# A change to a kernel

A Trainium2 kernel in raw Bass. Each change is traced through the code before it is run; then its result is given, and at the end why.

## The inputs

From the reference program:

~~~python
kernel_name = 'mk_gnn_resnorm_d2_gnn_r8_5ea9e6'
~~~

The reference program's inputs, by name, type and shape:

~~~text
x: float32 [12500, 64]
src: int32 [400000]
dst: int32 [400000]
L0_gnn_W: float32 [64, 128]
L0_gnn_b: float32 [64]
L0_gnn_gamma: float32 [64]
L0_gnn_beta: float32 [64]
L1_gnn_Ws1: float32 [64, 64]
L1_gnn_Wd1: float32 [64, 64]
L1_gnn_as1: float32 [2, 32]
L1_gnn_ad1: float32 [2, 32]
L1_gnn_b1: float32 [64]
L1_gnn_Ws2: float32 [64, 64]
L1_gnn_Wd2: float32 [64, 64]
L1_gnn_as2: float32 [2, 32]
L1_gnn_ad2: float32 [2, 32]
L1_gnn_b2: float32 [64]
L1_gnn_Ws3: float32 [64, 64]
L1_gnn_Wd3: float32 [64, 64]
L1_gnn_as3: float32 [2, 32]
L1_gnn_ad3: float32 [2, 32]
L1_gnn_b3: float32 [64]
~~~

## The kernel

This version passes the check below. Parts that the changes do not touch are left out, as marked.

~~~python
from contextlib import ExitStack
import numpy as np
import concourse.bass as bass
from concourse import mybir
P = 128
N, E, C, H, CH = 12500, 400000, 64, 2, 32
EPP = E // P
J = 25
SLOTS = 5
ITER = EPP // (J * SLOTS)
JI = J * SLOTS
CHUNKS = EPP // J
NPP = 98
NPAD = NPP * P
LASTN = N - (P - 1) * NPP
GN = 7
GROUPS = NPP // GN
PAIRS = GROUPS // 2
ROW = C + 4
SW = H * (CH + 1)
# ... lines 21 to 26 stand in the diff
BN_EPS, LN_EPS = 1e-5, 1e-5
# ... lines 28 to 34 stand in the diff
        def sb(name, shape, dt=f32):
            return ctx.enter_context(nc.sbuf_tensor(name, shape, dt))
        def ps(name, shape):
            return ctx.enter_context(nc.psum_tensor(name, shape, f32))
        def sem(name):
            return ctx.enter_context(nc.semaphore(name))
        def dram(name, shape, dt=f32):
            return nc.dram_tensor(name, shape, dt, kind="Internal").ap()
        table = dram("table", (NPAD, ROW))
        dst_term = dram("dst_term", (NPAD, C))
        sums = dram("sums", (E, ROW))
# ... lines 46 to 56 stand in the diff
        F = sb("F", [P, SW * J1])
        S = sb("S", [P, SW * J1])
        stage_rows = sb("stage_rows", [P, J, ROW])
        ein = sb("ein", [P, C * J])
        z = sb("z", [P, C * J])
        z2 = sb("z2", [P, C * J])
        run_max = sb("run_max", [P, H, J1])
        logit0 = sb("logit0", [P, H, J])
        logit = sb("logit", [P, H, J])
        exps = sb("exps", [P, 2, H, J])
# ... lines 67 to 72 stand in the diff
        mean = sb("mean", [P, GN])
        var = sb("var", [P, GN])
        hT = sb("hT", [C, GN * P])
        tstage = sb("tstage", [P, 2, GN * ROW])
        astage = sb("astage", [P, 2, GN * C])
        end_ids = sb("end_ids", [P, NPP + 2 * GN], i32)
        start_ids = sb("start_ids", [P, NPP], i32)
        end_ring = sb("end_ring", [P, 2, GN], i32)
        start_ring = sb("start_ring", [P, 2, GN], i32)
        has = sb("has", [P, NPP])
        first_ids = sb("first_ids", [P, 1], i32)
        patch_ids = sb("patch_ids", [P, 1], i32)
        first_rows = sb("first_rows", [P, ROW])
# ... lines 86 to 92 stand in the diff
        adb = sb("adb", [C, LAYERS, C])
        wcat = sb("wcat", [C, LAYERS, ROW])
        wl = sb("wl", [C, ROW])
        biasb = sb("biasb", [P, LAYERS, C])
        b0b = sb("b0b", [P, C])
        gammab = sb("gammab", [P, C])
# ... lines 99 to 101 left out
        bn = sb("bn", [P, 2, C])
        bn_s = sb("bn_s", [P, C])
        bn_t = sb("bn_t", [P, C])
        prev_i = sb("prev_i", [P, 1], i32)
# ... lines 106 to 123 stand in the diff
        sum_row = sb("sum_row", [SW, P + 1])
        tail_row = sb("tail_row", [SW, 2, P])
        patch = sb("patch", [P, ROW])
        pmax = sb("pmax", [P, 3, SW])
# ... lines 128 to 140 stand in the diff
        stage2 = rows[:, 3 * CW:3 * CW + J * ROW].rearrange("p (j r) -> p j r", r=ROW)
        in2 = rows[:, 3 * CW + J * ROW:3 * CW + J * ROW + C * J]
        conv_in, conv_u = (ein[:, :], in2), (z[:, :], z2[:, :])
        conv_x, conv_f, conv_s = (X[:, :], X2), (F[:, :], F2), (S[:, :], S2)
        conv_st = (stage_rows[:, :, :], stage2)
        X4 = X[:, :].rearrange("p (h c j) -> p h c j", h=H, j=J1)
        F4 = F[:, :].rearrange("p (h c j) -> p h c j", h=H, j=J1)
        S3 = S[:, :].rearrange("p (c j) -> p c j", j=J1)
        X3 = X[:, :].rearrange("p (c j) -> p c j", j=J1)
        F3 = F[:, :].rearrange("p (c j) -> p c j", j=J1)
        z3 = z[:, :].rearrange("p (c j) -> p c j", j=J)
        z23 = z2[:, :].rearrange("p (c j) -> p c j", j=J)
        ein_jc = ein[:, :].rearrange("p (j c) -> p j c", c=C)
        node4 = [node_rows[:, k, :].rearrange("p (n r) -> p n r", r=ROW) for k in range(2)]
# ... lines 155 to 171 stand in the diff
        conv_gathered = [sem(f"conv_gathered{k}") for k in range(SLOTS)]
        gat_gathered = [sem(f"gat_gathered{k}") for k in range(SLOTS)]
        ein_loaded, msgs_stored = sem("ein_loaded"), sem("msgs_stored")
# ... lines 175 to 179 left out
        nodes_fetched = [sem(f"nodes_fetched{k}") for k in range(2)]
        patch_gathered, patch_scattered = sem("patch_gathered"), sem("patch_scattered")
        out_stored = sem("out_stored")
# ... lines 183 to 191 stand in the diff
        h_ready, h_T, hT_ready, projected, staged = (
            sem(n) for n in ("h_ready", "h_T", "hT_ready", "projected", "staged"))
        stage_free = [sem(f"stage_free{k}") for k in range(2)]
# ... lines 195 to 209 left out
        x_p = x[0:(P - 1) * NPP, :].rearrange("(p i) c -> p i c", i=NPP)
        out_p = out[0:(P - 1) * NPP, :].rearrange("(p i) c -> p i c", i=NPP)
        PARTS = ((0, 112), (112, P - 1))
        table_p = table.rearrange("(p i) r -> p i r", i=NPP)
        dterm_p = dst_term.rearrange("(p i) r -> p i r", i=NPP)
        sums_p = sums.rearrange("(p j) r -> p j r", j=EPP)
# ... lines 216 to 222 stand in the diff
            def held(s, v):
                sp.wait_ge(s, v)
                sp.sem_inc(sp_turn, 1)
            sp.dma_start(dst_i, dst_p).then_inc(in_dst, 16)
# ... lines 227 to 234 stand in the diff
            sp.dma_start(w0[:, :], W0).then_inc(in_w0, 16)
            for t, v in ((b0b, b0), (gammab, gamma), (betab, beta)):
                sp.dma_start(t[:, :], v.partition_broadcast(P)).then_inc(in_w0, 16)
            sp.dma_start(src_ids[:, 0:EPP], src.rearrange("(p j) -> p j", j=EPP)).then_inc(in_src, 16)
            sp.dma_start(src_ids[:, EPP:EPP + JI], src.rearrange("(p j) -> p j", j=EPP)[:, 0:JI]).then_inc(in_src, 16)
# ... lines 240 to 250 left out
            def write_table(stage, h0):
                with sp.Fori(0, PAIRS) as it:
                    for k in range(2):
                        held(staged, 2 * (h0 + it) + k + 2)
                        sp.dma_start(table_p[:, bass.ds((2 * it + k) * GN, GN), :], tst[k]).then_inc(table_written[k], 16)
                        if stage == 0:
                            sp.dma_start(dterm_p[:, bass.ds((2 * it + k) * GN, GN), :], ast[k]).then_inc(table_written[k], 16)
                    for k in range(2):
                        done = h0 + it + 1
                        held(table_written[k], 32 * (it + 1) if stage == 0 else 16 * (done + PAIRS))
                        if stage > 0:
                            held(starts_scattered[k], 16 * GN * (done - PAIRS))
                        sp.sem_inc(stage_free[k], 1)
            write_table(0, 0)
            def load_terms(it, k):
                sp.dma_start(ast[k], dterm_p[:, bass.ds((2 * it + k) * GN, GN), :]).then_inc(terms_loaded[k], 16)
            for k in range(2):
                load_terms(0, k)
            with sp.Fori(1, PAIRS) as it:
                for k in range(2):
                    held(terms_scattered[k], 16 * GN * it)
# ... lines 272 to 277 left out
            with sp.Fori(0, CHUNKS) as c:
                held(ein_free, c + 1)
                sp.dma_start(ein[:, :], convd_p[:, bass.ds(c * (J * C), J * C)]).then_inc(ein_loaded, 16)
                held(z_ready, c + 1)
                sp.dma_start(msgs[bass.ds(c, 1), :, :].rearrange("a p n -> (a p) n"), z[:, :]).then_inc(msgs_stored, 16)
                held(msgs_stored, 16 * (c + 1))
                sp.sem_inc(z_free, 1)
            def load_msgs(c, k):
                sp.dma_start(conv_in[k], msgs[bass.ds(c, 1), :, :].rearrange("a p n -> (a p) n")).then_inc(msgs_loaded[k], 16)
            def store_sums(K, row0, k):
                held(rows_staged, K + 3)
                sp.dma_start(sums_p[:, bass.ds(row0, J), :], conv_st[k]).then_inc(sums_stored[k], 16)
            def sums_are_stored(k, uses):
# ... lines 291 to 300 stand in the diff
            conv_step(0, 0, True)
            with sp.Fori(0, CHUNKS // 2 - 1) as it:
                conv_step(2 * it + 1, 1, True)
# ... lines 304 to 311 left out
            def gat_layer(L):
                write_table(1, (L + 1) * PAIRS)
                held(firsts_gathered, 16 * (L + 2))
                with nc.allow_non_contiguous_dma(reason="two values per partition"):
                    sp.dma_start(gatd_p[:, 0:1, :].rearrange("p a r -> p (a r)"), first_rows[:, C + 2:ROW]).then_inc(firsts_written, 16)
                held(firsts_written, 16 * (L + 2))
                with sp.Fori(0, ITER) as it:
                    held(alpha_free, L * ITER + it + 1)
                    sp.dma_start(alpha_raw[:, :, :], gatd_p[:, bass.ds(it * JI, JI), :]).then_inc(alpha_loaded, 16)
                    for b in range(SLOTS):
                        K = (L + 1) * CHUNKS + it * SLOTS + b
                        store_sums(K, it * JI + b * J, 0)
# ... lines 324 to 326 left out
            half = NPP // 2
            for n, (a, b) in enumerate(((0, half), (half, NPP))):
                sp.wait_ge(out_ready, (n + 1) * GROUPS // 2)
                for lo, hi in PARTS:
                    sp.dma_start(out_p[lo:hi, a:b, :], feats[lo:hi, a:b, :]).then_inc(out_stored, 16)
                e = min(b, LASTN)
                sp.dma_start(out[(P - 1) * NPP + a:(P - 1) * NPP + e, :].rearrange("(a i) c -> a i c", a=1),
                             feats[P - 1:P, a:e, :]).then_inc(out_stored, 16)
            sp.wait_ge(out_stored, 96)
        @block.gpsimd
        def _(pool):
            def at(col):
                return bass.IndirectOffsetOnAxis(ap=col, axis=0)
            def gather(out_, table_, col):
                return pool.indirect_dma_start(out=out_, out_offset=None, in_=table_, in_offset=at(col))
            def scatter(table_, col, in_):
# ... lines 343 to 371 stand in the diff
                for n in range(GN):
                    scatter(target, start_ring[:, k, n:n + 1], values[:, n, :]).then_inc(scattered[k], 16)
            def table_done(uses):
                for k in range(2):
                    pool.wait_ge(stage_free[k], uses + 1)
                pool.sem_inc(pool_turn, 1)
            def gather_firsts(source, width):
                gather(first_rows[:, 0:width], source, first_ids[:, 0:1]).then_inc(firsts_gathered, 16)
            def edge_turn(gathered, K0, it, fills=()):
                for b in range(SLOTS):
                    pool.wait_ge(slot_ready, K0 + it * SLOTS + b + 1)
                    pool.sem_inc(pool_turn, 1)
                    for j in range(J):
                        gather(slot_rows[:, b, j, :], table, ring_ids[:, b * J + j:b * J + j + 1])\
                            .then_inc(gathered[b], 16)
                    for n in fills[b::SLOTS]:
                        zero_fill(n)
            def complete_first_rows(t):
                pool.wait_ge(sums_free, (t + 1) * CHUNKS + 2)
                pool.sem_inc(pool_turn, 1)
                gather(patch[:, :], sums, patch_ids[:, 0:1]).then_inc(patch_gathered, 16)
                pool.wait_ge(patch_ready, t + 1)
                pool.sem_inc(pool_turn, 1)
                scatter(sums, patch_ids[:, 0:1], patch[:, :]).then_inc(patch_scattered, 16)
                pool.wait_ge(patch_scattered, 16 * (t + 1))
                pool.sem_inc(pool_turn, 1)
            def fetch_nodes(t, it, k):
                pool.wait_ge(node_ids, t * (GROUPS + 2) + 2 * it + k + 1)
                pool.sem_inc(pool_turn, 1)
                for n in range(GN):
                    gather(node4[k][:, n, :], sums, end_ring[:, k, n:n + 1]).then_inc(nodes_fetched[k], 16)
# ... lines 403 to 409 stand in the diff
                    pool.wait_ge(terms_loaded[k], 16 * (it + 1))
                    pool.sem_inc(pool_turn, 1)
                    pool.wait_ge(starts_ready, 2 * it + k + 1)
                    pool.sem_inc(pool_turn, 1)
                    scatter_starts(k, conv_dst, ast[k], terms_scattered)
            with pool.Fori(1, ITER) as it:
                edge_turn(conv_gathered, 0, it)
            def shift(c, k, n):
                pool.wait_ge(msgs_loaded[k], 16 * (n + 1))
                pool.sem_inc(pool_turn, 1)
                pool.wait_ge(conv_u_free, c + 1)
                pool.tensor_tensor(conv_u[k].rearrange("p (c j) -> p c j", j=J),
                                   conv_in[k].rearrange("p (c j) -> p c j", j=J),
                                   bn_t[:, :, None].to_broadcast([P, C, J]), ALU.add).then_inc(shifted, 1)
# ... lines 424 to 428 left out
            with pool.Fori(0, LAYERS) as L:
                complete_first_rows(L)
                def scatter_alphas(it, k):
                    pool.wait_ge(staged, (L + 1) * GROUPS + 2 * it + k + 2)
                    pool.sem_inc(pool_turn, 1)
                    scatter_starts(k, gat_dst, tst[k][:, :, C + 2:ROW], starts_scattered)
# ... lines 435 to 443 left out
                gather_firsts(table, ROW)
                with pool.Fori(0, ITER) as it:
                    edge_turn(gat_gathered, (L + 1) * CHUNKS, it)
# ... lines 447 to 451 left out
        def _(act):
            def held(s, v):
                act.wait_ge(s, v)
                act.sem_inc(act_turn, 1)
            act.sem_inc(staged, 1)
            act.sem_inc(ein_free, 1)
            act.sem_inc(rows_staged, 2)
            act.wait_ge(in_x, 48)
            def project(stage, h0):
# ... lines 461 to 482 stand in the diff
            def tails(t):
                act.wait_ge(tail_in, 2 * t + 1)
# ... lines 485 to 490 stand in the diff
                nc.scalar.copy(start_ring[:, k, :], start_ids[:, k * GN:(k + 1) * GN]).then_inc(starts_ready, 1)
            with act.Fori(1, PAIRS) as it:
                for k in range(2):
                    held(terms_scattered[k], 16 * GN * it)
                    nc.scalar.copy(start_ring[:, k, :], start_ids[:, bass.ds((2 * it + k) * GN, GN)]).then_inc(starts_ready, 1)
            with act.Fori(0, CHUNKS) as c:
                act.wait_ge(ein_loaded, 16 * (c + 1))
                act.sem_inc(act_turn, 1)
                held(X_free, c + 1)
                nc.scalar.copy(F3[:, 0:C, 1:J1], keep[:, None, bass.ds(c * J, J)].to_broadcast([P, C, J]))
                nc.scalar.copy(X3[:, 0:C, 1:J1], ein_jc.rearrange("p j c -> p c j")).then_inc(X_ready, 1)
# ... lines 502 to 504 left out
            def decay(c, k):
                held(conv_sum, c + 1)
                nc.scalar.copy(conv_f[k].rearrange("p (c j) -> p c j", j=J1)[:, :, 1:J1],
                               keep[:, None, bass.ds(c * J, J)].to_broadcast([P, SW, J])).then_inc(conv_F, 1)
            def stage_sums(c, k):
# ... lines 510 to 512 left out
                nc.scalar.copy(conv_st[k][:, :, 0:SW],
# ... lines 514 to 521 left out
            def gat_pass(L):
                with act.Fori(0, ITER) as it:
                    for b in range(SLOTS):
                        K = L * CHUNKS + it * SLOTS + b
                        act.wait_ge(exps_in, K + 1)
                        for h in range(H):
                            nc.scalar.activation(F4[:, h, :, 1:J1],
                                                 exps[:, 0, h, None, :].to_broadcast([P, CH + 1, J]), ACT.Exp)
# ... lines 530 to 533 left out
                        nc.scalar.copy(stage_rows[:, :, SW:ROW], run_max[:, :, 1:J1].rearrange("p h j -> p j h"))
                        nc.scalar.copy(stage_rows[:, :, 0:SW], S3[:, :, 1:J1].rearrange("p c j -> p j c")).then_inc(rows_staged, 1)
# ... lines 536 to 546 left out
        def _(pe):
            pe.wait_ge(in_w0, 64)
            pe.wait_ge(consts_ready, 1)
# ... lines 550 to 566 stand in the diff
                        last.then_inc(h_T, 1)
                        pe.wait_ge(staged, q + 1)
                        pe.sem_inc(pe_turn, 1)
                        pe.wait_ge(hT_ready, q + 1)
# ... lines 571 to 578 stand in the diff
                pe.sem_inc(pe_turn, 1)
                for k in range(2):
                    last = nc.tensor.transpose(pR[0:SW, k * P:(k + 1) * P], ends[:, k, :], ident[:, :])
                last.then_inc(ends_T, 1)
                pe.wait_ge(carry_ready, t + 1)
                pe.sem_inc(pe_turn, 1)
                nc.tensor.transpose(pB[:, 0:SW], sum_row[:, 0:P], ident[0:SW, 0:SW])
                nc.tensor.transpose(pB[:, P:P + SW], max_row[:, 0:P], ident[0:SW, 0:SW]).then_inc(carry_T, 1)
            project(0, 0)
            pe.wait_ge(stat_ready, 1)
            nc.tensor.matmul(pS[:, 0:2 * C], ones[:, :], stat[:, :, :].rearrange("p a c -> p (a c)"),
# ... lines 590 to 595 left out
        def _(dve):
            v = nc.vector
            def bc(ap, shape):
                return ap.to_broadcast(shape)
# ... lines 600 to 621 stand in the diff
            dve.drain()
            v.tensor_tensor(flags[:, 3:4], flags[:, 0:1], flags[:, 1:2], ALU.mult)
            v.tensor_scalar(reset[:, :], keep[:, :], BIG, BIG, ALU.mult, ALU.subtract)
            v.tensor_copy(flags[:, 5:6], edge0[:, :])
            dve.drain()
            v.scalar_tensor_tensor(flags[:, 4:5], flags[:, 2:3], -1.0, flags[:, 5:6], ALU.add, ALU.add)
            v.tensor_scalar(flags[:, 3:4], flags[:, 3:4], BIG, BIG, ALU.mult, ALU.subtract)
# ... lines 629 to 699 stand in the diff
            v.tensor_scalar(tmp_none[:, :], query[:, 1:NPP + 1], float(E), None, ALU.add)
            dve.drain()
            v.memset(end_ids[:, NPP:NPP + 2 * GN], 0.0)
            v.tensor_copy(end_ids[:, 0:NPP], tmp_end[:, :])
            v.tensor_tensor(tmp_start[:, :], count[:, 0:NPP], tmp_none[:, :], ALU.subtract)
            dve.drain()
            v.tensor_tensor(tmp_start[:, :], tmp_start[:, :], has[:, :], ALU.mult)
            dve.drain()
            v.tensor_tensor(tmp_start[:, :], tmp_start[:, :], tmp_none[:, :], ALU.add)
            dve.drain()
            v.tensor_copy(start_ids[:, :], tmp_start[:, :]).then_inc(ids_ready, 1)
            dve.wait_ge(flag_T, 1)
            v.tensor_copy(reset_row[:, :], pR[0:SW, 0:P])
            dve.wait_ge(in_w, 16 * 5 * LAYERS)
            v.tensor_tensor(asb[:, :, :], ws[:, :, :], asb[:, :, :], ALU.mult)
            v.tensor_tensor(adb[:, :, :], wd[:, :, :], adb[:, :, :], ALU.mult)
            v.tensor_copy(wcat[:, :, 0:C], ws[:, :, :])
            dve.drain()
            v.tensor_reduce(wcat[:, :, C:C + 2], asb[:, :, :].rearrange("k l (h c) -> k l h c", h=H), AX, ALU.add)
            v.tensor_reduce(wcat[:, :, C + 2:ROW], adb[:, :, :].rearrange("k l (h c) -> k l h c", h=H), AX, ALU.add)
            for buf in (X, F, S, max_row, sum_row):
# ... lines 721 to 725 left out
            with dve.Fori(0, ITER) as it:
                for b in range(SLOTS):
# ... lines 728 to 731 left out
                    v.tensor_tensor_scan(S[:, 0:C * J1], F[:, 0:C * J1], X[:, 0:C * J1], 0.0, ALU.mult, ALU.add)\
                        .then_inc(X_free, 1)
                    dve.drain()
                    dve.wait_ge(conv_gathered[b], ONE_STEP * (it + 1))
                    dve.sem_inc(dve_turn, 1)
                    dve.wait_ge(z_free, c + 1)
                    v.tensor_tensor(z3, S3[:, 0:C, 1:J1], slot_rows[:, b, :, 0:C].rearrange("p j c -> p c j"),
                                    ALU.add).then_inc(z_ready, 1)
                    dve.drain()
                    v.tensor_copy(ring_ids[:, b * J:(b + 1) * J], src_ids[:, bass.ds((it + 1) * JI + b * J, J)])\
                        .then_inc(slot_ready, 1)
                    v.tensor_tensor(z2[:, :], z[:, :], z[:, :], ALU.mult)
                    v.tensor_reduce(part[:, 0, :], z3, AX, ALU.add)
                    dve.drain()
                    v.tensor_reduce(part[:, 1, :], z23, AX, ALU.add)
                    dve.drain()
                    v.tensor_tensor(stat[:, :, :], stat[:, :, :], part[:, :, :], ALU.add)
            dve.drain().then_inc(stat_ready, 1)
            dve.wait_ge(stat_summed, 1)
            v.tensor_scalar(bn[:, :, :].rearrange("p a c -> p (a c)"), pS[:, 0:2 * C], 1.0 / E, None, ALU.mult)
            v.tensor_tensor(b0b[:, :], b0b[:, :], sign[:, :], ALU.mult)
            v.tensor_tensor(gammab[:, :], gammab[:, :], sign[:, :], ALU.mult)
            dve.drain()
            v.tensor_tensor(part[:, 0, :], bn[:, 0, :], bn[:, 0, :], ALU.mult)
            v.tensor_tensor(part[:, 1, :], bn[:, 0, :], b0b[:, :], ALU.add)
            dve.drain()
            v.tensor_tensor(part[:, 0, :], bn[:, 1, :], part[:, 0, :], ALU.subtract)
            v.tensor_tensor(part[:, 1, :], b0b[:, :], part[:, 1, :], ALU.subtract)
            dve.drain()
            v.tensor_scalar(part[:, 0, :], part[:, 0, :], 0.0, BN_EPS, ALU.max, ALU.add)
# ... lines 762 to 765 left out
            v.tensor_tensor(bn_s[:, :], part[:, 0, :], gammab[:, :], ALU.mult)
# ... lines 767 to 782 left out
            def conv_step(c, k):
# ... lines 784 to 789 left out
                for h in range(H):
                    uh = u3[:, h * CH:(h + 1) * CH, :]
                    last = v.scalar_tensor_tensor(x4[:, h, 0:CH, 1:J1], uh, SLOPE0, uh, ALU.mult, ALU.max)
                last.then_inc(conv_u_free, 1)
# ... lines 794 to 797 left out
                v.tensor_tensor_scan(conv_s[k], conv_f[k], xk, 0.0, ALU.mult, ALU.add).then_inc(conv_sum, 1)
# ... lines 799 to 805 left out
            def complete_first_rows(t):
                last_row = stage_rows[:, J - 1, :]
                v.tensor_copy(ends[:, 0, :], last_row[:, 0:SW])
                for h in range(H):
                    last = v.tensor_copy(ends[:, 1, h * (CH + 1):(h + 1) * (CH + 1)],
                                         bc(last_row[:, SW + h:SW + h + 1], [P, CH + 1]))
                last.then_inc(ends_ready, 1)
# ... lines 813 to 818 left out
                v.tensor_tensor(tail_row[:, 0, :], tail_row[:, 0, :], max_row[:, 1:P + 1], ALU.subtract).then_inc(tail_in, 1)
# ... lines 820 to 834 left out
                v.tensor_tensor(pexp[:, 1, :], pmax[:, 1, :], pmax[:, 2, :], ALU.subtract).then_inc(tail_in, 1)
# ... lines 836 to 839 left out
                v.tensor_tensor(patch[:, 0:SW], pexp[:, 0, :], pexp[:, 1, :], ALU.add).then_inc(patch_ready, 1)
            def put_ids(g, k):
                v.tensor_copy(end_ring[:, k, :], end_ids[:, bass.ds(g * GN, GN)]).then_inc(node_ids, 1)
            def node_means(t, it, k, q):
# ... lines 844 to 852 left out
                if q is not None:
                    dve.wait_ge(h_T, q + 1)
# ... lines 855 to 859 left out
            def layer_norm(g, i, target):
                mine = feats[:, bass.ds(g * GN, GN), :]
# ... lines 862 to 873 left out
                v.tensor_scalar(var[:, :], var[:, :], 1.0 / C, LN_EPS, ALU.mult, ALU.add).then_inc(var_ready, 1)
# ... lines 875 to 879 left out
            def gat_pass(L):
                with dve.Fori(0, ITER) as it:
                    dve.drain()
                    dve.wait_ge(alpha_loaded, 16 * (L * ITER + it + 1))
                    v.tensor_copy(alpha_e[:, :, 0:1], alpha_e[:, :, JI:JI + 1])
                    dve.drain()
                    for h in range(H):
                        last = v.tensor_tensor_scan(alpha_e[:, h, 1:JI + 1], keep[:, bass.ds(it * JI, JI)],
                                                    alpha_raw[:, :, h], alpha_e[:, h, 0:1], ALU.mult, ALU.add)
                    last.then_inc(alpha_free, 1)
                    dve.drain()
                    for b in range(SLOTS):
                        K = L * CHUNKS + it * SLOTS + b
                        dve.wait_ge(gat_gathered[b], ONE_STEP * (L * ITER + it + 1))
# ... lines 894 to 918 left out
                        v.tensor_tensor_scan(S[:, :], F[:, :], X[:, :], 0.0, ALU.mult, ALU.add).then_inc(gat_sum, 1)
# ... lines 920 to 931 left out
            def after_conv(it, k):
# ... lines 933 to 938 left out
                v.tensor_copy(feats[:, bass.ds((2 * it + k) * GN, GN), :], hg[:, :, :]).then_inc(h_ready, 1)
# ... lines 940 to 943 left out
            with dve.Fori(1, LAYERS) as L:
# ... lines 945 to 948 left out
                def after_gat(it, k):
# ... lines 950 to 953 left out
                    v.tensor_scalar(hg[:, :, :], hg2[:, :, :], 0.0, None, ALU.max).then_inc(h_ready, 1)
# ... lines 955 to 978 left out
~~~

## The check

Each version is built for the chip and then run in the instruction-level simulator with its race detector on. The run must end, and the outputs must be finite and agree with the reference within bounds. A version can fail by a data race, a semaphore race, a deadlock, NaN or inf, wrong values, a read of memory that it has not written, or a refusal by the build. The simulator fills memory that was never written with NaN and refuses most reads of bytes that still belong to an earlier tile.

## Change 1, to the kernel above

~~~diff
--- before.py
+++ after.py
@@ -21,6 +21,8 @@
 J1 = J + 1
 QB, QS = 11, 3
 QN = QB * QS
+BL = 125
+BPP = EPP // BL
 LAYERS = 3
 BIG = 3.0e38
 TINY = 1.0e-30
@@ -28,7 +30,7 @@
 SLOPE0, SLOPE1 = 0.3, 0.2
 ONE_STEP = J * 16
 def build(nc, x, src, dst, W0, b0, gamma, beta, Ws, Wd, a_s, a_d, bias, out):
-    f32, i32 = mybir.dt.float32, mybir.dt.int32
+    f32, i32, bf16 = mybir.dt.float32, mybir.dt.int32, mybir.dt.bfloat16
     ALU, ACT, AX = mybir.AluOpType, mybir.ActivationFunctionType, mybir.AxisListType.X
     ctx = ExitStack()
     with ctx:
@@ -46,11 +48,10 @@
         conv_dst = dram("conv_dst", (E + NPAD, C))
         gat_dst = dram("gat_dst", (E + NPAD, 2))
         msgs = dram("msgs", (CHUNKS, P, C * J))
-        samples = dram("samples", (P, EPP // J))
         src_ids = sb("src_ids", [P, EPP + JI], i32)
         keep = sb("keep", [P, EPP])
         reset = sb("reset", [P, EPP])
-        feats = sb("feats", [P, NPP, C])
+        feats_pad = sb("feats_pad", [P, (NPP + GN) * C])
         rows = sb("rows", [P, SLOTS * J * ROW])
         ring_ids = sb("ring_ids", [P, JI], i32)
         X = sb("X", [P, SW * J1])
@@ -67,6 +68,7 @@
         alpha_raw = sb("alpha_raw", [P, JI, 2])
         alpha_e = sb("alpha_e", [P, H, JI + 1])
         node_rows = sb("node_rows", [P, 2, GN * ROW])
+        feats = feats_pad[:, 0:NPP * C].rearrange("p (n c) -> p n c", c=C)
         hg = sb("hg", [P, GN, C])
         hg2 = sb("hg2", [P, GN, C])
         rden = sb("rden", [P, GN, H])
@@ -86,7 +88,7 @@
         ident = sb("ident", [P, P])
         ones = sb("ones", [P, P])
         w0 = sb("w0", [C, 2 * C])
-        rhs0 = sb("rhs0", [C, 2 * C])
+        rhs0 = sb("rhs0", [C, ROW + C])
         ws = sb("ws", [C, LAYERS, C])
         wd = sb("wd", [C, LAYERS, C])
         asb = sb("asb", [C, LAYERS, C])
@@ -106,18 +108,22 @@
         flags = sb("flags", [P, 6])
         edge0 = sb("edge0", [P, 1], i32)
         sign = sb("sign", [P, C])
+        places = sb("places", [P, NPP])
         tmp_end, tmp_none, tmp_start = (sb(n, [P, NPP]) for n in ("tmp_end", "tmp_none", "tmp_start"))
         sq = sb("sq", [P, GN, C])
         bias_l = sb("bias_l", [P, C])
-        first_row = sb("first_row", [P, P])
+        tri = sb("tri", [P, P])
+        steps = sb("steps", [P, P])
+        before = sb("before", [P, 1])
+        hist = sb("hist", [P, NPP + 1])
         query = sb("query", [P, NPP + 1 + QN])
         count = sb("count", [P, NPP + 1])
         qi = sb("qi", [P, NPP + 1 + QN], i32)
-        blk = sb("blk", [P, QN])
-        sub = sb("sub", [P, QN])
+        blk = sb("blk", [P, NPP + 1 + QN])
         cnt = sb("cnt", [P, QB])
         blk_i = sb("blk_i", [P, QN], i32)
-        sub_i = sb("sub_i", [P, QN], i32)
+        step_i = sb("step_i", [P, P], i32)
+        owner, within = sb("owner", [P, BPP]), sb("within", [P, BPP])
         reset_row = sb("reset_row", [SW, P])
         ends = sb("ends", [P, 2, SW])
         max_row = sb("max_row", [SW, P + 1])
@@ -128,13 +134,13 @@
         pexp = sb("pexp", [P, 2, SW])
         dst_i = rows[:, 0:EPP].bitcast(i32)
         D = rows[:, EPP:2 * EPP]
-        samp = ein[:, 0:EPP // J]
-        got2 = [rows[:, k * QB * P:(k + 1) * QB * P].rearrange("p (q k) -> p q k", k=P) for k in range(QS)]
-        rest = rows[:, QS * QB * P:]
-        cmp_b = rest[:, 0:QB * P].rearrange("p (q k) -> p q k", k=P)
-        got3 = [rest[:, QB * P + k * QB * J:QB * P + (k + 1) * QB * J].bitcast(i32).rearrange("p (q k) -> p q k", k=J)
-                for k in range(QS)]
-        got3f = z2[:, 0:QB * J].rearrange("p (q k) -> p q k", k=J)
+        got = [rows[:, a:a + QB * BL].bitcast(i32).rearrange("p (q k) -> p q k", k=BL)
+               for a in (0, QB * BL, 2 * EPP)]
+        got_f = X[:, 0:QB * BL].rearrange("p (q k) -> p q k", k=BL)
+        cmp_b = ein[:, 0:QB * BL].rearrange("p (q k) -> p q k", k=BL)
+        hot_p = F[:, :].bitcast(bf16)[:, 0:BPP * P].rearrange("p (t q) -> p t q", q=P)
+        hot_i = S[:, :].bitcast(bf16)[:, 0:BPP * NPP].rearrange("p (t i) -> p t i", i=NPP)
+        wide = ein[:, :], X[:, :]
         slot_rows = rows[:, :].rearrange("p (s j r) -> p s j r", s=SLOTS, r=ROW)
         CW = SW * J1
         X2, F2, S2 = (rows[:, n * CW:(n + 1) * CW] for n in range(3))
@@ -155,17 +161,15 @@
         tst = [tstage[:, k, :].rearrange("p (n r) -> p n r", r=ROW) for k in range(2)]
         ast = [astage[:, k, :].rearrange("p (n r) -> p n r", r=C) for k in range(2)]
         pT = ps("pT", [P, 2, 512])
-        pP = ps("pP", [P, 512])
-        pA = ps("pA", [P, 512])
+        pP = ps("pP", [P, 3, 512])
+        conv_p6 = pP[:, 0:2, 0:3 * (ROW + C)].rearrange("p m (n r) -> p m n r", n=3)
         pR = ps("pR", [P, 512])
         pB = ps("pB", [P, 512])
         pS = ps("pS", [P, 512])
         in_dst, in_prev, in_src, in_x, in_w0, in_w = (
             sem(n) for n in ("in_dst", "in_prev", "in_src", "in_x", "in_w0", "in_w"))
         zero_filled = sem("zero_filled")
-        samples_in = sem("samples_in")
-        searched2 = [sem(f"searched2_{k}") for k in range(QS)]
-        searched3 = [sem(f"searched3_{k}") for k in range(QS)]
+        searched = [sem(f"searched{k}") for k in range(QS)]
         table_written = [sem(f"table_written{k}") for k in range(2)]
         starts_scattered = [sem(f"starts_scattered{k}") for k in range(2)]
         firsts_gathered, firsts_written = sem("firsts_gathered"), sem("firsts_written")
@@ -183,9 +187,9 @@
         zeros_ready, consts_ready, clears_done, conv_ready = (
             sem(n) for n in ("zeros_ready", "consts_ready", "clears_done", "conv_ready"))
         w0_T, w0_ready, wcat_ready = sem("w0_T"), sem("w0_ready"), sem("wcat_ready")
-        dst_ready, firstrow_ready = sem("dst_ready"), sem("firstrow_ready")
-        samples_ready = sem("samples_ready")
-        search2_ready, search3_ready, ids_ready = sem("search2_ready"), sem("search3_ready"), sem("ids_ready")
+        hot_ready, hist_ready, totals_ready, before_ready = (
+            sem(n) for n in ("hot_ready", "hist_ready", "totals_ready", "before_ready"))
+        search_ready, ids_ready = sem("search_ready"), sem("ids_ready")
         flag_ready, flag_T = sem("flag_ready"), sem("flag_T")
         pool_turn = sem("pool_turn")
         sp_turn, act_turn, pe_turn, dve_turn = (sem(n) for n in ("sp_turn", "act_turn", "pe_turn", "dve_turn"))
@@ -216,7 +220,7 @@
         convd_p = conv_dst[0:E, :].rearrange("(p j) r -> p (j r)", j=EPP)
         gatd_p = gat_dst[0:E, :].rearrange("(p j) r -> p j r", j=EPP)
         dst_p = dst.rearrange("(p j) -> p j", j=EPP)
-        dst_blocks = dst.rearrange("(b k) -> b k", k=J)
+        dst_blocks = dst.rearrange("(b k) -> b k", k=BL)
         block = ctx.enter_context(nc.Block())
         @block.sync
         def _(sp):
@@ -227,8 +231,6 @@
             sp.wait_ge(clears_done, 1)
             with nc.allow_non_contiguous_dma(reason="one id per partition"):
                 sp.dma_start(prev_i[1:P, :], dst_p[0:P - 1, EPP - 1:EPP]).then_inc(in_prev, 16)
-            sp.wait_ge(samples_ready, 1)
-            sp.dma_start(samples, samp).then_inc(samples_in, 16)
             for lo, hi in PARTS:
                 sp.dma_start(feats[lo:hi, :, :], x_p[lo:hi, :, :]).then_inc(in_x, 16)
             sp.dma_start(feats[P - 1:P, 0:LASTN, :], x[(P - 1) * NPP:N, :].rearrange("(a i) c -> a i c", a=1)).then_inc(in_x, 16)
@@ -291,10 +293,10 @@
                 held(sums_stored[k], 16 * uses)
                 sp.sem_inc(sums_free, 1)
             def conv_step(c, k, more):
-                store_sums(c, c * J, k)
                 if more:
                     held(shifted, c + 1)
                     load_msgs(c + 2, k)
+                store_sums(c, c * J, k)
             load_msgs(0, 0)
             sp.wait_ge(conv_ready, 1)
             load_msgs(1, 1)
@@ -343,29 +345,26 @@
                 return pool.indirect_dma_start(out=table_, out_offset=at(col), in_=in_, in_offset=None)
             pool.memset(ident[:, :], 0.0)
             pool.iota(qi[:, :], pattern=[[1, NPP + 1 + QN]], base=-1, channel_multiplier=NPP)
+            pool.memset(tri[:, :], 1.0)
+            pool.iota(step_i[:, :], pattern=[[NPP, P]], base=0, channel_multiplier=0)
             pool.iota(edge0[:, :], pattern=[[1, 1]], base=0, channel_multiplier=EPP)
             pool.drain()
             pool.affine_select(out=ident[:, :], in_=ident[:, :], compare_op=ALU.not_equal, fill=1.0, base=0,
-                               pattern=[[-1, P]], channel_multiplier=1).then_inc(consts_ready, 1)
-            pool.wait_ge(samples_in, 16)
+                               pattern=[[-1, P]], channel_multiplier=1)
+            pool.affine_select(out=tri[:, :], in_=tri[:, :], compare_op=ALU.is_gt, fill=0.0, base=0,
+                               pattern=[[1, P]], channel_multiplier=-1).then_inc(consts_ready, 1)
             def zero_fill(n):
                 pool.dma_start(convd_p[:, bass.ds(n * (JI * C), JI * C)].rearrange("p (a n) -> p a n", a=SLOTS),
                                z[:, None, :].to_broadcast([P, SLOTS, J * C])).then_inc(zero_filled, 16)
-            FILLS = 4
+            FILLS = 3
             pool.wait_ge(zeros_ready, 1)
             with pool.Fori(0, (NPP + 1) // QN) as it:
                 for k in range(QS):
-                    pool.wait_ge(search2_ready, it * QS + k + 1)
+                    pool.wait_ge(search_ready, it * QS + k + 1)
                     pool.sem_inc(pool_turn, 1)
                     for q in range(QB):
-                        gather(got2[k][:, q, 0:EPP // J], samples, blk_i[:, k * QB + q:k * QB + q + 1]).then_inc(searched2[k], 16)
-                for k in range(QS):
-                    pool.wait_ge(search3_ready, it * QS + k + 1)
-                    pool.sem_inc(pool_turn, 1)
-                    for q in range(QB):
-                        gather(got3[k][:, q, :], dst_blocks, sub_i[:, k * QB + q:k * QB + q + 1]).then_inc(searched3[k], 16)
-                for n in range(FILLS):
-                    zero_fill(it * FILLS + n)
+                        gather(got[k][:, q, :], dst_blocks, blk_i[:, k * QB + q:k * QB + q + 1]).then_inc(searched[k], 16)
+                    zero_fill(it * FILLS + k)
             pool.dma_start(gatd_p[:, :, :].rearrange("p (a j) r -> p a (j r)", a=5),
                            z[:, None, 0:EPP * 2 // 5].to_broadcast([P, 5, EPP * 2 // 5])).then_inc(zero_filled, 16)
             def scatter_starts(k, target, values, scattered):
@@ -403,7 +402,7 @@
             table_done(PAIRS)
             pool.wait_ge(search_done, 1)
             gather_firsts(dst_term, C)
-            edge_turn(conv_gathered, 0, 0, range(FILLS * (NPP + 1) // QN, ITER))
+            edge_turn(conv_gathered, 0, 0, range(FILLS * ((NPP + 1) // QN), ITER))
             pool.wait_ge(zero_filled, 16 * (ITER + 1))
             with pool.Fori(0, PAIRS) as it:
                 for k in range(2):
@@ -461,22 +460,26 @@
                 with act.Fori(0, PAIRS) as it:
                     for k in range(2):
                         q = 2 * (h0 + it) + k
-                        if stage == 0:
-                            held(h_T, q + 1)
-                            nc.scalar.copy(hg[:, :, :], feats[:, bass.ds(q * GN, GN), :]).then_inc(h_ready, 1)
                         if stage == 1:
                             deviation(2 * it + k)
                         act.wait_ge(h_T, q + 2)
                         nc.scalar.copy(hT[:, 0:4 * P], pT[0:C, 0, 0:4 * P])
                         nc.scalar.copy(hT[:, 4 * P:GN * P], pT[0:C, 1, 0:3 * P]).then_inc(hT_ready, 1)
+                        if stage == 0:
+                            nc.scalar.copy(hg[:, :, :], feats_pad[:, bass.ds((q + 1) * GN * C, GN * C)]
+                                           .rearrange("p (n c) -> p n c", c=C)).then_inc(h_ready, 1)
                         act.wait_ge(projected, q + 1)
                         act.sem_inc(act_turn, 1)
                         held(stage_free[k], h0 + it + 1)
                         if stage > 0:
                             nc.scalar.copy(start_ring[:, k, :], start_ids[:, bass.ds((2 * it + k) * GN, GN)])
                         else:
-                            nc.scalar.copy(ast[k], pA[:, 0:GN * C].rearrange("p (n r) -> p n r", r=C))
-                        nc.scalar.copy(tst[k], pP[:, 0:GN * ROW].rearrange("p (n r) -> p n r", r=ROW)).then_inc(staged, 1)
+                            for out_, a, b in ((tst[k], 0, ROW), (ast[k], ROW, ROW + C)):
+                                nc.scalar.copy(out_[:, 0:6, :].rearrange("p (m n) r -> p m n r", n=3), conv_p6[:, :, :, a:b])
+                                last = nc.scalar.copy(out_[:, 6, :], pP[:, 2, a:b])
+                            last.then_inc(staged, 1)
+                            continue
+                        nc.scalar.copy(tst[k], pP[:, 0, 0:GN * ROW].rearrange("p (n r) -> p n r", r=ROW)).then_inc(staged, 1)
             def deviation(i):
                 act.wait_ge(var_ready, i + 1)
                 nc.scalar.activation(var[:, :], var[:, :], ACT.Sqrt).then_inc(dev_ready, 1)
@@ -485,6 +488,7 @@
                 nc.scalar.activation(tail_row[:, :, :], tail_row[:, :, :], ACT.Exp).then_inc(tail_exp, 1)
                 act.wait_ge(tail_in, 2 * t + 2)
                 nc.scalar.activation(pexp[:, :, :], pexp[:, :, :], ACT.Exp).then_inc(tail_exp, 1)
+            nc.scalar.copy(hg[:, :, :], feats_pad[:, 0:GN * C].rearrange("p (n c) -> p n c", c=C)).then_inc(h_ready, 1)
             project(0, 0)
             act.wait_ge(ids_ready, 1)
             for k in range(2):
@@ -550,17 +554,21 @@
             for k in range(2):
                 last = nc.tensor.transpose(pT[0:C, 0, k * C:(k + 1) * C], w0[:, k * C:(k + 1) * C], ident[0:C, 0:C])
             last.then_inc(w0_T, 1)
-            pe.wait_ge(dst_ready, 1)
-            nc.tensor.matmul(pR[:, 0:P], first_row[:, :], ident[:, :], start=True, stop=True).then_inc(firstrow_ready, 1)
+            pe.sem_inc(h_T, 1)
+            pe.wait_ge(w0_ready, 1)
+            pe.wait_ge(hot_ready, 1)
+            for t in range(BPP):
+                last = nc.tensor.matmul(pS[:, 0:NPP], hot_p[:, t, :], hot_i[:, t, :], start=(t == 0), stop=(t == BPP - 1))
+            last.then_inc(hist_ready, 1)
+            pe.wait_ge(totals_ready, 1)
+            nc.tensor.matmul(pS[:, 128:129], tri[:, :], hist[:, NPP:NPP + 1], start=True, stop=True).then_inc(before_ready, 1)
             pe.wait_ge(flag_ready, 1)
             nc.tensor.transpose(pR[0:SW, 0:P], ends[:, 0, :], ident[:, :]).then_inc(flag_T, 1)
-            pe.sem_inc(h_T, 1)
-            pe.wait_ge(w0_ready, 1)
             def project(stage, h0):
                 with pe.Fori(0, PAIRS) as it:
                     for k in range(2):
                         q = 2 * (h0 + it) + k
-                        pe.wait_ge(h_ready, q + 1)
+                        pe.wait_ge(h_ready, q + 1 + (stage > 0))
                         pe.sem_inc(pe_turn, 1)
                         for n in range(GN):
                             last = nc.tensor.transpose(pT[0:C, n // 4, (n % 4) * P:(n % 4 + 1) * P], hg[:, n, :], ident[:, :])
@@ -571,8 +579,10 @@
                         for n in range(GN):
                             lhsT = hT[:, n * P:(n + 1) * P]
                             if stage == 0:
-                                nc.tensor.matmul(pA[:, n * C:(n + 1) * C], lhsT, rhs0[:, C:2 * C], start=True, stop=True)
-                            last = nc.tensor.matmul(pP[:, n * ROW:(n + 1) * ROW], lhsT, wl[:, :], start=True, stop=True)
+                                o = (n % 3) * (ROW + C)
+                                last = nc.tensor.matmul(pP[:, n // 3, o:o + ROW + C], lhsT, rhs0[:, :], start=True, stop=True)
+                            else:
+                                last = nc.tensor.matmul(pP[:, 0, n * ROW:(n + 1) * ROW], lhsT, wl[:, :], start=True, stop=True)
                         last.then_inc(projected, 1)
             def tails(t):
                 pe.wait_ge(ends_ready, t + 1)
@@ -600,22 +610,68 @@
             v.memset(z[:, :], 0.0).then_inc(zeros_ready, 1)
             v.memset(prev_i[:, :], -1)
             v.memset(feats[96:P, LASTN:NPP, :], 0.0)
+            v.memset(feats_pad[:, NPP * C:], 0.0)
             dve.drain().then_inc(clears_done, 1)
             v.memset(ones[:, :], 1.0)
             dve.wait_ge(in_dst, 16)
             v.tensor_copy(D, dst_i)
             dve.drain()
-            v.tensor_copy(samp, D[:, 0:EPP:J]).then_inc(samples_ready, 1)
-            v.tensor_copy(first_row[:, :], bc(D[:, 0:1], [P, P])).then_inc(dst_ready, 1)
             v.tensor_copy(first_ids[:, :], D[:, 0:1])
+            dve.wait_ge(consts_ready, 1)
+            v.tensor_copy(query[:, :], qi[:, :])
+            v.tensor_copy(steps[:, :], step_i[:, :])
+            dve.drain()
+            firsts = D[:, 0:EPP:BL]
+            for lo, hi in ((0, BPP // 2), (BPP // 2, BPP)):
+                n = hi - lo
+                w = wide[lo > 0][:, 0:n * P].rearrange("p (t q) -> p t q", q=P)
+                v.tensor_tensor(w, firsts[:, lo:hi, None].to_broadcast([P, n, P]),
+                                steps[:, None, :].to_broadcast([P, n, P]), ALU.is_ge)
+                dve.drain()
+                v.tensor_reduce(owner[:, lo:hi], w, AX, ALU.add)
+            dve.drain()
+            v.tensor_scalar(owner[:, :], owner[:, :], -1.0, float(NPP), ALU.add, ALU.mult)
+            dve.drain()
+            v.tensor_tensor(within[:, :], firsts, owner[:, :], ALU.subtract)
+            v.tensor_tensor(hot_p, owner[:, :, None].to_broadcast([P, BPP, P]),
+                            steps[:, None, :].to_broadcast([P, BPP, P]), ALU.is_equal)
+            dve.drain()
+            v.tensor_scalar(places[:, :], query[:, 1:NPP + 1], query[:, 1:2], None, ALU.subtract)
+            dve.drain()
+            v.tensor_tensor(hot_i, within[:, :, None].to_broadcast([P, BPP, NPP]),
+                            places[:, None, :].to_broadcast([P, BPP, NPP]), ALU.is_equal).then_inc(hot_ready, 1)
+            dve.wait_ge(in_w0, 64)
+            v.tensor_scalar(sign[:, :], gammab[:, :], 0.0, None, ALU.is_ge)
+            dve.drain()
+            v.tensor_scalar(sign[:, :], sign[:, :], 2.0, 1.0, ALU.mult, ALU.subtract)
+            dve.drain()
+            dve.wait_ge(w0_T, 1)
+            v.tensor_tensor(rhs0[:, 0:C], pT[0:C, 0, C:2 * C], sign[0:C, :], ALU.mult)
+            v.tensor_tensor(rhs0[:, ROW:ROW + C], pT[0:C, 0, 0:C], sign[0:C, :], ALU.mult)
+            v.memset(rhs0[:, C:ROW], 0.0)
+            dve.drain()
+            v.tensor_tensor(rhs0[:, ROW:ROW + C], rhs0[:, ROW:ROW + C], rhs0[:, 0:C], ALU.subtract).then_inc(w0_ready, 1)
+            v.memset(hist[:, 0:1], 0.0)
+            v.memset(has[:, :], 1.0)
+            dve.drain()
+            dve.wait_ge(hist_ready, 1)
+            v.tensor_tensor_scan(hist[:, 1:NPP + 1], has[:, :], pS[:, 0:NPP], 0.0, ALU.mult, ALU.add).then_inc(totals_ready, 1)
+            dve.wait_ge(before_ready, 1)
+            v.tensor_copy(before[:, :], pS[:, 128:129])
+            v.memset(blk[:, NPP + 1:], 0.0)
+            dve.drain()
+            v.tensor_scalar(blk[:, 0:NPP + 1], hist[:, :], before[:, 0:1], 1.0, ALU.add, ALU.subtract)
+            dve.drain()
+            v.tensor_scalar(blk[:, 0:NPP + 1], blk[:, 0:NPP + 1], 0.0, None, ALU.max)
+            dve.drain()
+            for k in range(QS):
+                v.tensor_copy(blk_i[:, k * QB:(k + 1) * QB], blk[:, k * QB:(k + 1) * QB]).then_inc(search_ready, 1)
             v.tensor_tensor(keep[:, 1:EPP], D[:, 1:EPP], D[:, 0:EPP - 1], ALU.is_equal)
             v.memset(keep[:, 0:1], 0.0)
             v.tensor_scalar(reset[:, :], D, D[:, 0:1], None, ALU.is_equal)
             v.tensor_tensor(flags[:, 1:2], D[:, 0:1], D[:, EPP - 1:EPP], ALU.is_equal)
             dve.wait_ge(in_prev, 16)
             v.tensor_copy(flags[:, 4:5], prev_i[:, :])
-            dve.wait_ge(consts_ready, 1)
-            v.tensor_copy(query[:, :], qi[:, :])
             dve.drain()
             v.tensor_tensor(flags[:, 0:1], D[:, 0:1], flags[:, 4:5], ALU.is_equal)
             v.tensor_reduce(flags[:, 2:3], reset[:, :], AX, ALU.add)
@@ -629,71 +685,24 @@
             v.tensor_scalar(flags[:, 0:1], flags[:, 0:1], BIG, BIG, ALU.mult, ALU.subtract)
             dve.drain()
             v.tensor_copy(patch_ids[:, :], flags[:, 4:5])
-            def among_firsts(base, k):
-                mine = query[:, bass.ds(base + k * QB, QB)]
-                my = slice(k * QB, (k + 1) * QB)
-                v.tensor_tensor(cmp_b, mine[:, :, None].to_broadcast([P, QB, P]),
-                                first_row[:, None, :].to_broadcast([P, QB, P]), ALU.is_ge)
-                dve.drain()
-                v.tensor_reduce(cnt[:, :], cmp_b, AX, ALU.add)
-                dve.drain()
-                v.tensor_scalar(blk[:, my], cnt[:, :], -1.0, 0.0, ALU.add, ALU.max)
-                dve.drain()
-                v.tensor_copy(blk_i[:, my], blk[:, my]).then_inc(search2_ready, 1)
-            def among_samples(base, it, k):
-                mine = query[:, bass.ds(base + k * QB, QB)]
-                my = slice(k * QB, (k + 1) * QB)
-                dve.wait_ge(searched2[k], 16 * QB * (it + 1))
-                v.tensor_tensor(cmp_b[:, :, 0:EPP // J], mine[:, :, None].to_broadcast([P, QB, EPP // J]),
-                                got2[k][:, :, 0:EPP // J], ALU.is_ge)
-                dve.drain()
-                v.tensor_reduce(cnt[:, :], cmp_b[:, :, 0:EPP // J], AX, ALU.add)
-                dve.drain()
-                v.tensor_scalar(cnt[:, :], cnt[:, :], -1.0, 0.0, ALU.add, ALU.max)
-                dve.drain()
-                v.scalar_tensor_tensor(sub[:, my], blk[:, my], float(EPP // J), cnt[:, :], ALU.mult, ALU.add)
-                dve.drain()
-                v.tensor_copy(sub_i[:, my], sub[:, my]).then_inc(search3_ready, 1)
-            def among_ids(base, it, k):
-                mine = query[:, bass.ds(base + k * QB, QB)]
-                my = slice(k * QB, (k + 1) * QB)
-                dve.wait_ge(searched3[k], 16 * QB * (it + 1))
-                v.tensor_copy(got3f, got3[k])
-                dve.drain()
-                v.tensor_tensor(cmp_b[:, :, 0:J], mine[:, :, None].to_broadcast([P, QB, J]), got3f, ALU.is_ge)
-                dve.drain()
-                v.tensor_reduce(cnt[:, :], cmp_b[:, :, 0:J], AX, ALU.add)
-                dve.drain()
-                v.scalar_tensor_tensor(count[:, bass.ds(base + k * QB, QB)], sub[:, my], float(J), cnt[:, :],
-                                       ALU.mult, ALU.add)
-                dve.drain()
             dve.wait_ge(in_src, 32)
             v.tensor_copy(ring_ids[:, :], src_ids[:, 0:JI]).then_inc(slot_ready, SLOTS)
-            dve.wait_ge(firstrow_ready, 1)
-            v.tensor_copy(first_row[:, :], pR[:, 0:P])
-            dve.drain()
             v.tensor_copy(ends[:, 0, :], bc(flags[:, 3:4], [P, SW])).then_inc(flag_ready, 1)
-            for k in range(QS):
-                among_firsts(0, k)
-            dve.wait_ge(in_w0, 64)
-            v.tensor_scalar(sign[:, :], gammab[:, :], 0.0, None, ALU.is_ge)
-            dve.drain()
-            v.tensor_scalar(sign[:, :], sign[:, :], 2.0, 1.0, ALU.mult, ALU.subtract)
-            dve.drain()
-            dve.wait_ge(w0_T, 1)
-            v.tensor_tensor(rhs0[:, 0:C], pT[0:C, 0, C:2 * C], sign[0:C, :], ALU.mult)
-            v.tensor_tensor(rhs0[:, C:2 * C], pT[0:C, 0, 0:C], sign[0:C, :], ALU.mult)
-            v.memset(wl[:, C:ROW], 0.0)
-            dve.drain()
-            v.tensor_copy(wl[:, 0:C], rhs0[:, 0:C])
-            v.tensor_tensor(rhs0[:, C:2 * C], rhs0[:, C:2 * C], rhs0[:, 0:C], ALU.subtract).then_inc(w0_ready, 1)
             with dve.Fori(0, (NPP + 1) // QN) as it:
                 for k in range(QS):
-                    among_samples(it * QN, it, k)
-                for k in range(QS):
-                    among_firsts(it * QN + QN, k)
-                for k in range(QS):
-                    among_ids(it * QN, it, k)
+                    my = slice(k * QB, (k + 1) * QB)
+                    dve.wait_ge(searched[k], 16 * QB * (it + 1))
+                    v.tensor_copy(got_f, got[k])
+                    dve.drain()
+                    v.tensor_tensor(cmp_b, query[:, bass.ds(it * QN + k * QB, QB)][:, :, None].to_broadcast([P, QB, BL]),
+                                    got_f, ALU.is_ge)
+                    v.tensor_copy(blk_i[:, my], blk[:, bass.ds((it + 1) * QN + k * QB, QB)]).then_inc(search_ready, 1)
+                    dve.drain()
+                    v.tensor_reduce(cnt[:, :], cmp_b, AX, ALU.add)
+                    dve.drain()
+                    v.scalar_tensor_tensor(count[:, bass.ds(it * QN + k * QB, QB)], blk[:, bass.ds(it * QN + k * QB, QB)],
+                                           float(BL), cnt[:, :], ALU.mult, ALU.add)
+                    dve.drain()
             dve.drain().then_inc(search_done, 1)
             v.tensor_tensor(has[:, :], count[:, 1:NPP + 1], count[:, 0:NPP], ALU.is_gt)
             v.tensor_scalar(tmp_end[:, :], count[:, 1:NPP + 1], -1.0, 0.0, ALU.add, ALU.max)
~~~

### Trace

1. The hunks in order.
- Constants: BL = 125, BPP = 3125/125 = 25; `bf16` is named.
- Buffers: `samples`, `first_row`, `sub`, `sub_i` go. `feats` becomes a view of `feats_pad`. `rhs0` grows to 132 columns and `blk` to 132. `places`, `tri`, `steps`, `before`, `hist`, `step_i`, `owner`, `within` are new.
- Views: `got` in `rows`; `got_f` and half of `wide` in `X`; `cmp_b` and the other half in `ein`; `hot_p` in `F`, `hot_i` in `S`.
- PSUM: `pA` goes and `pP` has three banks.
- Semaphores: `searched`, `search_ready`, `hot_ready`, `hist_ready`, `totals_ready`, `before_ready` replace the sample and search sets.
- SP: the samples store goes; `conv_step` loads before it stores.
- Pool: `tri`, `step_i`, one gather level, FILLS = 3.
- ACT: `hg` is filled one group ahead; stage 0 evacuates three banks.
- PE: histogram and prefix matmuls, 132-column projection.
- DVE: block histogram and a one-level search.

2. Space. PSUM banks: pT 2 + pP 3 + pR, pB, pS = 8, exactly the bank count in the Trainium skill's PSUM page. In SBUF, `feats_pad` adds 1792 bytes and the small tensors about 2.7 KB net. The printed allocations, with `betab`, `stat` and `part` taken as ordinary C-wide tensors, total about 192,000 bytes against roughly 208 KiB usable. Both fit.

3. Do the views fit? `hot_p` needs 25·128 = 3200 bf16 and F holds 1716·2 = 3432. `hot_i` needs 2450. The halves of `wide` need 12·128 = 1536 of 1600 in `ein` and 13·128 = 1664 of 1716 in X. `got` covers 0..1375, 1375..2750 and 6250..7625; D is 3125..6250 and rows has 8500. So gathers land on `dst_i` (dead after `v.tensor_copy(D, dst_i)`) or past D. DVE still reads D for `keep` and `reset` while gathers run; no overlap. `got_f` and `cmp_b` need 1375 columns. All fit.

4. Is the search right? `qi` gives query[p,j] = 98p+j−1. `steps` is 98q; the count of steps ≤ first, less one, times 98 gives `owner`, and `within` is the remainder 0..97. `places` is i = 0..97. The 25 accumulated matmuls give pS[q,i] = the number of blocks whose first id is 98q+i. The operands are bf16 zeros and ones and PSUM is fp32, so this is exact.

`tri` keeps 1 where q − p > 0, so `before[q]` sums earlier totals. hist[j] counts i ≤ j−1, matching the query. blk = hist + before − 1, clamped at 0, at most 3199. `count = blk*125 + cnt`. For query −1: blk 0, cnt 0, count 0. Correct.

5. RAW on DVE. The VectorE page warns that its pipeline flush does not make a same-engine read safe.
- `query` and `steps` are drained before use.
- Each `wide` write is drained before its reduce, and `owner` before and after its scaling.
- `within` and `places` are drained before `hot_i`.
- `hist[:, 0:1]` and `has` are drained before the scan.
- `before`, `hist` and the blk tail are drained before `tensor_scalar(blk...)`, and both blk updates before `blk_i`.
- `rhs0` is drained before the subtract.

Closed.

6. Startup cycle? DVE posts `hot_ready`, then waits `in_w0` 64 and `w0_T`. PE posts `w0_T` after `in_w0` and `consts_ready`, then waits `w0_ready` and `hot_ready`. DVE posts `w0_ready`, then waits `hist_ready`; PE posts it, waits `totals_ready`, and posts `before_ready`. `flag_ready` follows on DVE. SP needs only `clears_done` to proceed to the w0 loads. No cycle.

Bank pS: the scan reads it before `totals_ready`; only then does PE write column 128. DVE reads that after `before_ready`. No two engines meet there.

7. `consts_ready` now sits on the `tri` select alone; is `ident` covered? On Pool each core finishes its share of one instruction before the next, by the GPSIMD page, and the increment waits for all eight cores. So `ident` is complete. Both selects read memsets from before `pool.drain()`.

8. Search loop counts. DVE posts `search_ready` 1, 2, 3. Pool, it = 0, k = 0..2, waits 1..3 and issues 11 gathers each. DVE waits 176 on `searched[k]`, copies `got[k]`, drains, then rewrites `blk_i` and posts 4..6. Pool at it = 1 waits 4..6, so both `got[k]` and the old indices are free. At it = 2 DVE reads blk at 99..131, memset to 0, and count ends at 99. The last three posts go unused. X and `ein` reuse across k is separated by drains.

Fills: n = 0..8 in the loop, then `range(9, 25)` in the edge turn, plus the gat fill: 26, equal to `16 * (ITER + 1)`.

9. Scratch reused later: the memset of X, F, S follows on DVE, after `hist_ready`, so PE is finished with F and S. SP's load of `ein` comes after `held(terms_scattered...)`, and Pool scatters only after `search_done`. Ordered.

10. The `hg` prefetch. ACT fills group 0 after `in_x` 48 and posts `h_ready` 1. PE q = 0 waits 1, transposes, and h_T goes 1 to 2. ACT waits h_T 2, copies hT, then fills group 1 and posts 2. PE q = 1 waits 2. At q = 13 ACT reads columns 6272..6720, the pad. Its memset precedes `clears_done`, which SP awaits before the x loads. That posts 15, unused in stage 0.

Stage 1, q = 14 waits 16: fifteen from ACT and one from DVE. Could DVE overwrite `hg` before ACT's extra write? h_T 15 alone no longer orders that. But the extra copy precedes ACT's conv copies on the strict FIFO, and `X_ready` from those gates DVE's edge loop long before the node means. The exact wait line is in a part left out, but `stat_ready` and the conv passes also lie between.

11. Stage 0 projection. n = 0..5 goes to banks 0 and 1 at 0, 132, 264, ending at 396; n = 6 goes to bank 2 at 0. Each matmul starts and stops alone, so clearing a bank's bits harms nothing. ACT reads a 4-D view: columns 0..68 to `tst`, 68..132 to `ast`, and n = 6 separately; `rhs0` has that column order with zeros at 64..68. `staged` is posted once per group, on the last copy. PE's next matmuls wait `staged` q+1, and ACT waits `projected` before rewriting hT. `wl` loses its first-stage value; stage 1 needs it rewritten from `wcat`, in lines left out.

12. SP `conv_step` order: does waiting for `shifted` c+1 before storing c stall? Shift c needs the load issued at step c−2 and `conv_u_free` c+1, hence at most DVE's reading of an earlier u. Such a step depends on sums stored earlier by SP, not on store c. The initial count of `conv_u_free` is left out, but even with one, only step c−1's multiply is needed. The load targets `conv_in[k]`, freed by the shift. No cycle.

13. Removed names: no printed line still uses `pA`, `first_row`, `samples` or `sub`. The riskiest new access is the extra `hg` write at q = 13, closed by ACT's order and the `X_ready` chain. No fault was found; a residue remains in omitted lines. The forecast is a pass.

Verdict before the run: it passes the check (chance of passing: 86 in 100).

### Result

The version passed the check.

## Why change 1 passed

A near version deadlocked:

~~~text
DeadlockException: Deadlock detected!
simulate(): machine quiescent with 12 timeline(s) still parked — deadlock:
  Core 0: PE waits for DVE, DVE waits for PE.
  The program has branches, so an instruction said to be still to come may never run.
  Core 0: PE is stuck at I-2774 (Matmult, kernel.py:558): flag_ready (Sem155) is 0 and must be >= 1. DVE I-3019 (TensorCopy, kernel.py:690) would add 1, but comes 31 instructions after I-2986, where DVE is stuck.
  Core 0: DVE is stuck at I-2986 (TensorScalarPtr, kernel.py:658): hist_ready (Sem150) is 0 and must be >= 1. PE I-2802 (Matmult, kernel.py:563) would add 1, but comes 27 instructions after I-2774, where PE is stuck.
[cut]
~~~

From that version to this one:

~~~diff
--- before.py
+++ after.py
@@ -555,6 +555,4 @@
                 last = nc.tensor.transpose(pT[0:C, 0, k * C:(k + 1) * C], w0[:, k * C:(k + 1) * C], ident[0:C, 0:C])
             last.then_inc(w0_T, 1)
-            pe.wait_ge(flag_ready, 1)
-            nc.tensor.transpose(pR[0:SW, 0:P], ends[:, 0, :], ident[:, :]).then_inc(flag_T, 1)
             pe.sem_inc(h_T, 1)
             pe.wait_ge(w0_ready, 1)
@@ -565,4 +563,6 @@
             pe.wait_ge(totals_ready, 1)
             nc.tensor.matmul(pS[:, 128:129], tri[:, :], hist[:, NPP:NPP + 1], start=True, stop=True).then_inc(before_ready, 1)
+            pe.wait_ge(flag_ready, 1)
+            nc.tensor.transpose(pR[0:SW, 0:P], ends[:, 0, :], ident[:, :]).then_inc(flag_T, 1)
             def project(stage, h0):
                 with pe.Fori(0, PAIRS) as it:
~~~

The new histogram makes PE and DVE hand work back and forth at start-up, so the order of PE's waits decides the case. DVE runs `hot_ready`, waits `hist_ready`, posts `totals_ready`, waits `before_ready`, and only further down posts `flag_ready` on the copy into `ends[:, 0, :]`. PE therefore must not wait for `flag_ready` until it has posted `hist_ready` and `before_ready`. Here `pe.wait_ge(flag_ready, 1)` stands after the `tri` matmul, and so follows both.

In the near version the same wait and its `flag_T` transpose stood directly after `last.then_inc(w0_T, 1)`. Its message shows the closed cycle: PE stuck at I-2774 with `flag_ready` 0, while its `hist_ready` post, I-2802, comes 27 instructions later; DVE stuck at I-2986 with `hist_ready` 0, while its `flag_ready` post, I-3019, comes 31 instructions later. Each engine's queue goes no further than its own blocked wait, so neither post can issue. The two lines moved are the whole difference.

The rule comes from the code and the message: a wait must not precede, on one engine, a post that the awaited engine needs first.

On a chip. No chip run of this version is shown, and a pass in the simulator leaves that open.

The trace in hindsight. The forecast was right. Step 6 decided it: it follows `hot_ready`, `hist_ready`, `totals_ready` and `before_ready`, and notes that `flag_ready` comes later on DVE, but does not place PE's `flag_ready` wait, the line on which the near version failed. Step 13 names the extra `hg` write as riskiest instead.

Step 2 is false in one number: "about 2.7 KB net" is 2,164 bytes; the total of about 192,000 recounts.

Step 10 rests partly on left-out lines, though printed lines order the write: ACT's last `hg` copy precedes `staged`, then SP's `stage_free`, Pool's `table_done(PAIRS)`, and the `conv_gathered` wait in DVE's edge loop. Steps 11 (`wl`) and 12 (`conv_u_free`) also rest on left-out lines; the pass settles both for the simulator.

To carry over. When a change adds a round trip between two engines at start-up, list each engine's waits and posts in program order. Check that every older wait on the partner's later post stands after the posts that the partner needs to reach it.
